# A change to a kernel

A Trainium2 kernel in raw Bass. Each change is traced through the code before it is run; then its result is given, and at the end why.

## The inputs

From the reference program:

~~~python
kernel_name = 'mk_macaron_d4_jaxref_r8_46a4c3'
~~~

The reference program's inputs, by name, type and shape:

~~~text
L0_attn_x: float32 [2, 1024, 128]
L0_attn_log_A: float32 [128]
L0_attn_B_w: float32 [128, 128]
L0_attn_B_b: float32 [128]
L0_attn_C_w: float32 [128, 128]
L0_attn_C_b: float32 [128]
L0_ffn_cn_w1: float32 [128, 128]
L0_ffn_cn_b1: float32 [128]
L0_ffn_cn_w2: float32 [128, 64]
L0_ffn_cn_b2: float32 [64]
L0_ffn_cn_w3: float32 [64, 32]
L0_ffn_cn_b3: float32 [32]
L0_ffn_cn_w4: float32 [32, 1]
L0_ffn_cn_b4: float32 [1]
L0_ffn_gc_w1: float32 [128, 64]
L0_ffn_gc_b1: float32 [64]
L0_ffn_gc_w2: float32 [64, 32]
L0_ffn_gc_b2: float32 [32]
L0_ffn_gc_w3: float32 [32, 1]
L0_ffn_gc_b3: float32 [1]
L0_ffn_adaptive_range: float32 [1]
L1_attn_Wq: float32 [128, 128]
L1_attn_bq: float32 [128]
L1_attn_Wk: float32 [128, 128]
L1_attn_bk: float32 [128]
L1_attn_Wv: float32 [128, 128]
L1_attn_bv: float32 [128]
L1_attn_Wo: float32 [128, 128]
L1_attn_bo: float32 [128]
L1_ffn_router_w: float32 [128, 8]
L1_ffn_up_w: float32 [7, 128, 512]
L1_ffn_gate_w: float32 [7, 128, 512]
L1_ffn_down_w: float32 [7, 512, 128]
L1_ffn_shared_up_w: float32 [128, 512]
L1_ffn_shared_gate_w: float32 [128, 512]
L1_ffn_shared_down_w: float32 [512, 128]
L2_attn_norm_w: float32 [128]
L2_attn_norm_b: float32 [128]
L2_attn_qkv_w: float32 [384, 128]
L2_attn_qkv_b: float32 [384]
L2_attn_proj_w: float32 [128, 128]
L2_attn_proj_b: float32 [128]
L2_ffn_w1_w: float32 [512, 128]
L2_ffn_w1_s: float32 [512]
L2_ffn_w2_w: float32 [512, 128]
L2_ffn_w2_s: float32 [512]
L2_ffn_h1_w: float32 [512, 512]
L2_ffn_h1_s: float32 [512]
L2_ffn_h2_w: float32 [512, 512]
L2_ffn_h2_s: float32 [512]
L2_ffn_w3_w: float32 [128, 512]
L2_ffn_w3_s: float32 [128]
L3_attn_norm1_w: float32 [128]
L3_attn_norm2_w: float32 [128]
L3_attn_g_wq: float32 [128, 128]
L3_attn_g_kv_down: float32 [128, 32]
L3_attn_g_k_up: float32 [32, 32]
L3_attn_g_v_up: float32 [32, 32]
L3_attn_g_wo: float32 [128, 128]
L3_attn_l_wq: float32 [128, 128]
L3_attn_l_wk: float32 [128, 32]
L3_attn_l_wv: float32 [128, 32]
L3_attn_l_wo: float32 [128, 128]
L3_ffn_Wg: float32 [128, 32]
L3_ffn_W1: float32 [32, 128, 64]
L3_ffn_W2: float32 [32, 64, 128]
L3_ffn_W3: float32 [32, 128, 64]
L3_ffn_Ws1: float32 [128, 128]
L3_ffn_Ws2: float32 [128, 128]
L3_ffn_Ws3: float32 [128, 128]
~~~

## The kernel

This version passes the check below. Parts that the changes do not touch are left out, as marked.

~~~python
from contextlib import ExitStack
import numpy as np
import concourse.bass as bass
from concourse import mybir
ALU = mybir.AluOpType
ACT = mybir.ActivationFunctionType
AX = mybir.AxisListType
F32 = mybir.dt.float32
BF16 = mybir.dt.bfloat16
U16 = mybir.dt.uint16
I32 = mybir.dt.int32
P = 128
D = 128
NB, T = 2, 1024
N = NB * T
NT = N // P
CH = 512
# ... lines 18 to 20 left out
def columns(widths):
    at, out = 0, {}
    for name, w in widths:
        out[name] = (at, w)
        at += w
    return out, at
# ... lines 27 to 64 left out
        self.psum = ctx.enter_context(nc.psum_tensor("psum", [P, 8, CH], F32))
# ... lines 66 to 167 left out
def coupling_stage(core, w0, w0_in, tag):
# ... lines 169 to 174 left out
    with ExitStack() as ctx:
# ... lines 176 to 201 left out
        def bank(layer, c, odd):
# ... lines 203 to 207 left out
        def _(v):
# ... lines 209 to 215 left out
            for b in range(NB):
                v.wait_ge(ln.xnT_ready, NC // NB * (b + 1))
                v.tensor_reduce(ctx_sum[:, b:b + 1], core.xnT[:, b * T:(b + 1) * T], AX.X, ALU.add).then_inc(sum_ready, 1)
# ... lines 219 to 360 left out
def top1_stage(core, w1, w1_in, dram_experts, sorted_x, sorted_y, scattered, gathered, call, tag):
# ... lines 362 to 372 left out
    with ExitStack() as ctx:
# ... lines 374 to 378 left out
        most = core.sb(ctx, tag + "most", [P, NT])
# ... lines 380 to 424 left out
        def reach(eng, sem, count):
            if not isinstance(count, int) or count > 0:
                eng.wait_ge(sem, count)
# ... lines 428 to 436 left out
        def _(sp):
# ... lines 438 to 442 left out
            def load(pair, odd):
                reach(sp, turn_pe, pair * 2 + odd - 1)
# ... lines 445 to 460 left out
        def _(g):
# ... lines 462 to 468 left out
            for t in range(NT):
                at = bass.IndirectOffsetOnAxis(ap=place_out[:, t:t + 1], axis=0)
                g.indirect_dma_start(routed[:, t, :], None, sorted_y, at).then_inc(gathered[t], 16)
        @block.scalar
        def _(act):
# ... lines 474 to 477 left out
            def gate(n, odd):
                reach(act, hid_ready, n - 1)
                act.wait_ge(gate_pe, n + 1)
                act.activation(silu[:, odd, :], core.psum[:, GATE[odd], :], ACT.Silu).then_inc(silu_ready, 1)
            def step(pair, odd, parts):
# ... lines 483 to 485 left out
                if 1 in parts:
                    reach(act, down_pe, k + DOWN0 - 2)
# ... lines 488 to 495 left out
        def _(pe):
# ... lines 497 to 503 left out
            def shared_up(n0, c, j):
                n = n0 + j
                xc = core.xnT[:, c * CH:(c + 1) * CH]
                reach(pe, silu_ready, n - 1)
                pe.matmul(core.psum[:, GATE[n % 2], :], shared[:, GATE_AT + j * P:GATE_AT + (j + 1) * P], xc, start=True, stop=True).then_inc(gate_pe, 1)
                reach(pe, hid_ready, n - 1)
                pe.matmul(core.psum[:, UP[n % 2], :], shared[:, UP_AT + j * P:UP_AT + (j + 1) * P], xc, start=True, stop=True).then_inc(up_pe, 1)
            def shared_down(n0, d, c):
                pe.wait_ge(hid_ready, n0 + HT)
                reach(pe, out_read, d - 1)
# ... lines 514 to 518 left out
            def turn(pair, odd):
                pe.wait_ge(rows_in[odd], pair * 16 + 16)
                reach(pe, rowsT_ready, pair * 2 + odd)
# ... lines 522 to 524 left out
            def weights(e, at, n):
                return experts[:, bass.ds(e, 1), at:at + n].rearrange("p o c -> p (o c)")
            def step(pair, odd, parts):
# ... lines 528 to 536 left out
                if 1 in parts:
                    pe.wait_ge(hid_ready, k + HID0)
                    reach(pe, hidT_ready, k - 1)
# ... lines 540 to 570 left out
        def _(v):
# ... lines 572 to 577 left out
            s.chain(v.tensor_reduce(most[:, :], lp, AX.X, ALU.max))
            v.tensor_tensor(logit[:, :, :], lp, wide(most[:, :]), ALU.subtract).then_inc(shifted, 1)
# ... lines 580 to 582 left out
            s.chain(v.tensor_reduce(most[:, :], first[:, :, :], AX.X, ALU.max))
            v.tensor_tensor(chosen[:, :, :].rearrange("p e t -> p t e"), first[:, :, :], wide(most[:, :]), ALU.is_equal).then_inc(chosen_ready, 1)
            v.wait_ge(exps, 1)
            s.chain(v.tensor_reduce(total[:, :], prob[:, :, :], AX.X, ALU.add))
# ... lines 587 to 593 left out
            s.did(v.tensor_reduce(count[:, :], in_tile, AX.X, ALU.add))
# ... lines 595 to 606 left out
            s.chain(v.tensor_reduce(place[:, :], taken[:, :, :].rearrange("p e t -> p t e"), AX.X, ALU.add))
# ... lines 608 to 611 left out
            s.chain(v.tensor_reduce(owner[:, :], passed[:, :, :].rearrange("p e b -> p b e"), AX.X, ALU.add))
# ... lines 613 to 632 left out
            def step(pair, odd, parts):
                k = pair * 2 + odd
                if 0 in parts:
                    turned(k + 1, 1 - odd)
                    reach(v, hidT_pe, k - 1)
# ... lines 638 to 755 left out
    def __init__(self, core, ctx, tag, src, dst, rms=False, eps=LN_EPS):
# ... lines 757 to 824 left out
class Split:
# ... lines 826 to 851 left out
    def sync(self, sp, c, i):
        n = 2 * c + i
        b, at = divmod(c * CH, T)
        sp.wait_ge(self.part_ready, self.PARTS * (n + 1))
        dst = self.scratch[i][:, b, :, at:at + CH].rearrange("p r t -> r p t")
# ... lines 857 to 861 left out
HEADS, HD = 16, 8
def rope_project_stage(core, w3, w3_in, v_all, scratch, tag):
# ... lines 864 to 868 left out
    with ExitStack() as ctx:
# ... lines 870 to 891 left out
        def _(pe):
# ... lines 893 to 900 left out
                pe.wait_ge(heads_ready, t + 1)
                for i in range(2):
                    ins = pe.transpose(core.psum[:, T_BANK[i], (t % TPC) * P:(t % TPC + 1) * P], heads[:, t % 2, i, :], core.c("ident"))
                    if t % TPC == TPC - 1:
                        ins.then_inc(sp_.heads_pe, 1)
                    elif i == 1:
                        ins.then_inc(turned, 1)
            for t in range(NT):
                pe.wait_ge(ln.xnT_ready, t // TPC + 1)
                if t >= 2:
                    pe.wait_ge(cos_step, 2 * (t - 1))
                    pe.wait_ge(v_ready, t - 1)
                xt = core.xnT[:, t * P:(t + 1) * P]
                for bank, name, bias, n in ((QK_BANK, "qk", "qk_b", QK), (V_BANK, "v", "v_b", D)):
                    pe.matmul(core.psum[:, bank[t % 2], 0:n], w("ones", 1), w(bias, 1), start=True, stop=False)
                    ins = pe.matmul(core.psum[:, bank[t % 2], 0:n], xt, w(name), start=False, stop=True)
                ins.then_inc(qk_pe, 1)
                if t:
                    turn(t - 1)
            turn(NT - 1)
        @block.scalar
        def _(act):
            act.wait_ge(w3_in, 16)
            for c in range(NC):
                ln.scalar(act, c)
            for t in range(NT):
                act.wait_ge(qk_pe, t + 1)
                act.activation(v_all[:, t, :], core.psum[:, V_BANK[t % 2], 0:D], ACT.Copy).then_inc(v_ready, 1)
                if t % TPC == 1 and t > TPC:
                    for i in range(2):
                        sp_.scalar(act, t // TPC - 1, i, core.psum[:, T_BANK[i], :])
            for i in range(2):
                sp_.scalar(act, NC - 1, i, core.psum[:, T_BANK[i], :])
        @block.vector
        def _(v):
            v.wait_ge(w3_in, 16)
            ln.vector(v)
            def table(name, t):
                a, n = L1_COLS[name]
                tab = w3[:, a + (t % (T // P)) * HD:a + (t % (T // P)) * HD + HD]
                return tab.unsqueeze(1).unsqueeze(1).broadcast_to([P, 2, HEADS, HD])
            def four(a):
                return a.rearrange("p i (h d) -> p i h d", d=HD)
            for t in range(NT):
                ps = core.psum[:, QK_BANK[t % 2], :].rearrange("p (i r f) -> p i r f", i=2, r=2)
                v.wait_ge(qk_pe, t + 1)
                if t:
                    v.wait_ge(heads_ready, t)
                v.tensor_tensor(four(cosed[:, :, :]), four(ps[:, :, 0, :]), table("cos", t), ALU.mult).then_inc(cos_step, 1)
                v.tensor_tensor(four(sined[:, :, :]), four(ps[:, :, 1, :]), table("sin", t), ALU.mult).then_inc(cos_step, 1)
                v.wait_ge(cos_step, 2 * t + 2)
                if t >= 2:
                    u = t - 2
                    v.wait_ge(turned, u // TPC * (TPC - 1) + min(u % TPC + 1, TPC - 1))
                    if u // TPC * TPC + TPC - 1 == u:
                        v.wait_ge(sp_.heads_pe, 2 * (u // TPC + 1))
                v.tensor_tensor(heads[:, t % 2, :, :], cosed[:, :, :], sined[:, :, :], ALU.add).then_inc(heads_ready, 1)
                if t % TPC == 1 and t > TPC:
                    for i in range(2):
                        sp_.vector(v, t // TPC - 1, i, core.psum[:, T_BANK[i], :])
            for i in range(2):
                sp_.vector(v, NC - 1, i, core.psum[:, T_BANK[i], :])
def attend_stage(core, masks, masks_in, v_all, scratch, kv_heads, guard, w_out, w_out_in, b_out, out, tag):
    nc = core.nc
    PARTS = Split.PARTS
    PAIRS = PARTS ** 2
    ROWS = PAIRS * HD
    KROWS = ROWS + (PARTS if guard else 0)
    SCALE = HD ** -0.5
    KT = T // P
    G = 4
    GPB = HEADS // G
    GROUPS = NB * GPB
    VH = 1 if kv_heads < HEADS else G
    RING = 4
    STACK = 2 * PAIRS * 16
    EXPS = KT * G
    LEAD = 2
    O_BANK, MAX_BANK = 4, 6
    units = [(hh, qt, lo, min(lo + CH, (qt + 1) * P)) for hh in range(G) for qt in range(KT) for lo in range(0, (qt + 1) * P, CH)] if guard else []
# ... lines 981 to 988 stand in the diff
        return [(a, b) for a, b in ((lo, min(hi, CH)), (max(lo, CH), hi)) if a < b]
    def reach(eng, sem, count):
        if not isinstance(count, int) or count > 0:
            eng.wait_ge(sem, count)
    def groups(eng, step):
        lead = LEAD if guard else 0
        step(0, True)
        with eng.Fori(1, GROUPS - lead) as n:
            step(n, True)
        for n in range(GROUPS - lead, GROUPS):
            step(n, False)
    with ExitStack() as ctx:
        qs = core.sb(ctx, tag + "qs", [KROWS, RING, G, T], BF16)
        ks = core.sb(ctx, tag + "ks", [96, RING, VH, T], BF16)
        vslot = core.sb(ctx, tag + "vslot", [P, KT, VH, 32])
        probs = core.sb(ctx, tag + "probs", [P, 2, G, T])
        o = core.sb(ctx, tag + "o", [P, T])
        otok = core.sb(ctx, tag + "otok", [P, NT, D])
        sums = core.sb(ctx, tag + "sums", [P, KT, G])
        most = core.sb(ctx, tag + "most", [P, G, MAXES])
        least = core.sb(ctx, tag + "least", [P, G, KT])
        rest = core.sb(ctx, tag + "rest", [G * KT, 2, P])
        most_parts = core.sb(ctx, tag + "most_parts", [G * KT, PARTS, P], BF16)
        stack_in = core.sem(ctx, tag + "stack_in")
        started = core.sem(ctx, tag + "started")
        set_up = core.sem(ctx, tag + "set_up")
        ones_set = core.sem(ctx, tag + "ones_set")
        max_pe = core.sem(ctx, tag + "max_pe")
        max_read = core.sem(ctx, tag + "max_read")
        max_turned = core.sem(ctx, tag + "max_turned")
        max_step = core.sem(ctx, tag + "max_step")
        max_in = core.sem(ctx, tag + "max_in")
        vslot_ready = core.sem(ctx, tag + "vslot_ready")
        score_pe = core.sem(ctx, tag + "score_pe")
        probs_ready = core.sem(ctx, tag + "probs_ready")
        pv_pe = core.sem(ctx, tag + "pv_pe")
        o_copied = core.sem(ctx, tag + "o_copied")
        o_turned = core.sem(ctx, tag + "o_turned")
        sums_ready = core.sem(ctx, tag + "sums_ready")
        o_ready = core.sem(ctx, tag + "o_ready")
        oT_pe = core.sem(ctx, tag + "oT_pe")
        oT_ready = core.sem(ctx, tag + "oT_ready")
        y_pe = core.sem(ctx, tag + "y_pe")
        y_added = core.sem(ctx, tag + "y_added")
        block = core.block(ctx)
        def flat(bank):
            return core.psum[:, bank:bank + 2, :].rearrange("p b c -> p (b c)")
        def mask(name):
            a, n = MASK_COLS[name]
            return masks[:, a:a + n]
        def stack(tile, rows, n, head, lo, hi):
            return tile[0:rows, bass.ds(n % RING, 1), head, lo:hi].rearrange("r o t -> r (o t)")
        @block.sync
        def _(sp):
            def place(n):
                return n % RING if isinstance(n, int) else sp.snap(n % RING)
            def load(n, slot):
                for i in range(PARTS):
                    for j in range(PARTS):
                        r = (i * PARTS + j) * HD
                        for tile, src, heads in ((qs, scratch[0][i], G), (ks, scratch[1][j], VH)):
                            rows = src.rearrange("b r t -> (b r) t")[bass.ds(n * (heads * HD), heads * HD), :]
                            dst = tile[r:r + HD, bass.ds(slot, 1), :, :].rearrange("r o h t -> r (o h) t")
                            sp.dma_start(dst, rows.rearrange("(h d) t -> d h t", d=HD)).then_inc(stack_in, 16)
            def maximum(n, slot):
                sp.wait_ge(max_step, n * MAX_STEPS + MAX_STEPS)
                for p in range(PARTS):
                    dst = qs[ROWS + p:ROWS + p + 1, bass.ds(slot, 1), :, :].rearrange("r o h (k q) -> r (o h k) q", q=P)
                    sp.dma_start(dst, most_parts[:, p:p + 1, :]).then_inc(max_in, 16)
            if guard:
                sp.wait_ge(ones_set, 1)
            load(0, 0)
            if guard:
                sp.wait_ge(started, 1)
                sp.wait_ge(ones_set, RING)
                load(1, 1)
                maximum(0, 0)
                sp.wait_ge(started, 2)
                load(2, 2)
                maximum(1, 1)
                sp.wait_ge(started, 3)
                load(3, 3)
                with sp.Fori(1, GROUPS - RING + 1) as n:
                    max_slot, slot = place(n + 1), place(n + 3)
                    maximum(n + 1, max_slot)
                    sp.wait_ge(started, n + 3)
                    load(n + 3, slot)
                for n in range(GROUPS - RING + 2, GROUPS):
                    maximum(n, n % RING)
            else:
                with sp.Fori(1, GROUPS) as n:
                    slot = place(n)
                    sp.wait_ge(started, n)
                    load(n, slot)
        @block.gpsimd
        def _(g):
            s = Steps(g, set_up)
            s.chain(g.memset(vslot[:, :, :, :], 0.0))
            s.chain(g.memset(vslot[:, :, :, HD:HD + 1], 1.0))
            def values_of(n):
                src = v_all[:, bass.ds(n // GPB * KT, KT), bass.ds(n % GPB * (VH * HD), VH * HD)].rearrange("p k (h d) -> p k h d", d=HD)
                g.tensor_copy(vslot[:, :, :, 0:HD], src).then_inc(vslot_ready, 1)
            values_of(0)
            with g.Fori(1, GROUPS) as n:
                g.wait_ge(pv_pe, n * KT)
                values_of(n)
        @block.tensor
        def _(pe):
            pe.wait_ge(masks_in, 16)
            def max_unit(n, u):
# ... lines 1099 to 1108 stand in the diff
                if u == 0:
                    ins.then_inc(started, 1)
                if last:
                    ins = pe.matmul(s[:, hi - lo - P:hi - lo], mask("ident"), mask("future_key"), start=False, stop=True)
                ins.then_inc(max_pe, 1)
            def max_turn(n):
                pe.wait_ge(max_step, n * MAX_STEPS + 2)
                pe.transpose(core.psum[0:G * KT, MAX_BANK, 0:P], least[:, :, :].rearrange("p h k -> p (h k)"), core.c("ident")).then_inc(max_turned, 1)
            def scores(n, kt, hh):
                m = kt * G + hh
# ... lines 1119 to 1124 stand in the diff
                s = flat(2 * (m % 2))
                for lo, hi in spans(kt * P, T):
                    ins = pe.matmul(s[:, lo:hi], stack(ks, KROWS, n, hh if VH == G else 0, kt * P, (kt + 1) * P), stack(qs, KROWS, n, hh, lo, hi),
                                    start=True, stop=lo != kt * P)
                if m == 0 and not guard:
                    ins.then_inc(started, 1)
                pe.matmul(s[:, kt * P:(kt + 1) * P], mask("ident"), mask("past_query"), start=False, stop=True).then_inc(score_pe, 1)
            def values(n, kt, part, parts):
                if part == 0:
                    pe.wait_ge(probs_ready, n * EXPS + (kt + 1) * G)
                    if kt == 0:
                        pe.wait_ge(vslot_ready, n + 1)
                        reach(pe, o_ready, n)
                width = (T - kt * P) // parts
                for lo, hi in spans(kt * P + part * width, kt * P + (part + 1) * width):
                    for hh in range(G):
                        ins = pe.matmul(flat(O_BANK)[32 * hh:32 * hh + 32, lo:hi], vslot[:, kt, hh if VH == G else 0, :],
                                        probs[:, kt % 2, hh, lo:hi], start=kt == 0 and lo % CH == 0, stop=kt == KT - 1,
                                        tile_position=(0, 32 * hh), skip_group_check=True)
                if part == parts - 1:
                    ins.then_inc(pv_pe, 1)
            def turn(n):
                pe.wait_ge(o_copied, n + 1)
                for t in range(KT):
                    ins = pe.transpose(flat(O_BANK)[:, t * P:(t + 1) * P], o[:, t * P:(t + 1) * P], core.c("ident"))
                ins.then_inc(o_turned, 1)
            def step(n, ahead):
                later = not (isinstance(n, int) and n == 0)
                last = isinstance(n, int) and n == GROUPS - 1
# ... lines 1154 to 1160 stand in the diff
                        elif hh == 2:
                            if later:
# ... lines 1163 to 1177 stand in the diff
            pe.wait_ge(w_out_in, 16)
            pe.wait_ge(o_ready, GROUPS)
            for c in range(NC):
                if c >= 2:
                    pe.wait_ge(oT_ready, c - 1)
                for t in range(TPC):
                    ins = pe.transpose(core.psum[:, c % 2, t * P:(t + 1) * P], otok[:, TPC * c + t, :], core.c("ident"))
                ins.then_inc(oT_pe, 1)
            for c in range(NC):
                pe.wait_ge(oT_ready, c + 1)
                if c >= 2:
                    pe.wait_ge(y_added, c - 1)
                for t in range(TPC):
                    dst = core.psum[:, 2 + c % 2, t * P:(t + 1) * P]
                    if b_out is not None:
                        pe.matmul(dst, b_out[0], b_out[1], start=True, stop=False)
                    ins = pe.matmul(dst, core.xnT[:, c * CH + t * P:c * CH + (t + 1) * P], w_out, start=b_out is None, stop=True)
                ins.then_inc(y_pe, 1)
        @block.scalar
        def _(act):
            def copy_o(n):
                act.wait_ge(pv_pe, n * KT + KT)
                reach(act, o_turned, n)
                act.activation(o[:, :], flat(O_BANK), ACT.Copy).then_inc(o_copied, 1)
            def step(n, ahead):
                later = not (isinstance(n, int) and n == 0)
                for kt in range(KT):
                    for hh in range(G):
                        m = kt * G + hh
                        if hh == 0:
                            reach(act, pv_pe, n * KT + kt - 1)
                        act.wait_ge(score_pe, n * EXPS + m + 1)
                        act.activation(probs[:, kt % 2, hh, kt * P:T], flat(2 * (m % 2))[:, kt * P:T], ACT.Exp, scale=SCALE).then_inc(probs_ready, 1)
                        if m == 0 and later:
                            copy_o(n - 1)
            groups(act, step)
            copy_o(GROUPS - 1)
            for c in range(NC):
                act.wait_ge(oT_pe, c + 1)
                act.activation(core.xnT[:, c * CH:(c + 1) * CH], core.psum[:, c % 2, :], ACT.Copy).then_inc(oT_ready, 1)
        @block.vector
        def _(v):
            def max_unit(n, u):
# ... lines 1221 to 1227 stand in the diff
                v.tensor_tensor(most[:, :, both:KT], most[:, :, both:KT], most[:, :, KT + both:2 * KT], ALU.max).then_inc(max_step, 1)
                v.wait_ge(max_step, n * MAX_STEPS + 1)
                v.tensor_scalar(least[:, :, :], most[:, :, 0:KT], -1.0, None, ALU.mult).then_inc(max_step, 1)
            def split(n):
                v.wait_ge(max_turned, n + 1)
                reach(v, max_in, n * (PARTS * 16))
                left = core.psum[0:G * KT, MAX_BANK, 0:P]
                for p in range(PARTS):
                    v.tensor_copy(most_parts[:, p, :], left).then_inc(max_step, 1)
                    if p < PARTS - 1:
                        v.wait_ge(max_step, n * MAX_STEPS + 3 + 2 * p)
                        v.tensor_tensor(rest[:, p, :], left, most_parts[:, p, :], ALU.subtract).then_inc(max_step, 1)
                        v.wait_ge(max_step, n * MAX_STEPS + 4 + 2 * p)
                        left = rest[:, p, :]
            def normalise(n):
                v.wait_ge(o_turned, n + 1)
                turned = flat(O_BANK).rearrange("p (t h f) -> p t h f", h=G, f=32)
                v.reciprocal(sums[:, :, :], turned[:, :, :, HD]).then_inc(sums_ready, 1)
                v.wait_ge(sums_ready, n + 1)
                dst = otok[:, bass.ds(n // GPB * KT, KT), bass.ds(n % GPB * (G * HD), G * HD)].rearrange("p t (h d) -> p t h d", d=HD)
                v.tensor_tensor(dst, turned[:, :, :, 0:HD], sums[:, :, :].unsqueeze(3).broadcast_to([P, KT, G, HD]), ALU.mult).then_inc(o_ready, 1)
            def step(n, ahead):
                later = not (isinstance(n, int) and n == 0)
                last = isinstance(n, int) and n == GROUPS - 1
                if later:
                    normalise(n - 1)
                if guard and not last:
                    split(n + 1)
                for slot in range(EXPS):
                    if ahead:
                        for u in unit_range(slot):
                            max_unit(n + LEAD, u)
                if guard and ahead:
                    negate(n + LEAD)
            if guard:
                for slot in range(RING):
# ... lines 1264 to 1273 stand in the diff
                v.wait_ge(y_pe, c + 1)
                tiles = slice(TPC * c, TPC * (c + 1))
                y = core.psum[:, 2 + c % 2, :].rearrange("p (t d) -> p t d", d=D)
                v.tensor_tensor(out[:, tiles, :], out[:, tiles, :], y, ALU.add).then_inc(y_added, 1)
def attend_window_stage(core, masks, masks_in, v_all, scratch, kv_heads, guard, window, w_out, w_out_in, b_out, addends, tag):
    nc = core.nc
    PAIRS = Split.PARTS ** 2
    ROWS = PAIRS * HD
    KROWS = ROWS + (Split.PARTS if guard else 0)
    SCALE = HD ** -0.5
    KT = T // P
    G = 4
    GROUPS = HEADS // G
    VH = 1 if kv_heads < HEADS else G
    STEPS = KT * G
    WIDE = P + window if window else 0
    def spans(kt):
        a, b = kt * P, min(T, kt * P + WIDE) if window else T
        return [(lo, hi) for lo, hi in ((a, min(b, CH)), (max(a, CH), b)) if lo < hi]
    with ExitStack() as ctx:
        qs = core.sb(ctx, tag + "qs", [KROWS, HEADS, T], BF16)
        ks = core.sb(ctx, tag + "ks", [96, kv_heads, T], BF16)
        vslot = core.sb(ctx, tag + "vslot", [P, KT, VH, 32])
        probs = core.sb(ctx, tag + "probs", [P, 2, G, WIDE or T])
        o = core.sb(ctx, tag + "o", [P, T])
        otok = core.sb(ctx, tag + "otok", [P, NT, D])
        sums = core.sb(ctx, tag + "sums", [P, KT, G])
        most = core.sb(ctx, tag + "most", [P, HEADS, KT])
        mostT = core.sb(ctx, tag + "mostT", [P, 2, P])
        most_parts = core.sb(ctx, tag + "most_parts", [P, Split.PARTS, P], BF16)
        stack_in = core.sem(ctx, tag + "stack_in")
        stack_free = core.sem(ctx, tag + "stack_free")
        set_up = core.sem(ctx, tag + "set_up")
        max_pe = core.sem(ctx, tag + "max_pe")
        max_read = core.sem(ctx, tag + "max_read")
        max_turned = core.sem(ctx, tag + "max_turned")
        max_step = core.sem(ctx, tag + "max_step")
        max_in = core.sem(ctx, tag + "max_in")
        vslot_ready = core.sem(ctx, tag + "vslot_ready")
        score_pe = core.sem(ctx, tag + "score_pe")
        probs_ready = core.sem(ctx, tag + "probs_ready")
        pv_pe = core.sem(ctx, tag + "pv_pe")
        o_copied = core.sem(ctx, tag + "o_copied")
        o_turned = core.sem(ctx, tag + "o_turned")
        sums_ready = core.sem(ctx, tag + "sums_ready")
        o_ready = core.sem(ctx, tag + "o_ready")
        oT_pe = core.sem(ctx, tag + "oT_pe")
        oT_ready = core.sem(ctx, tag + "oT_ready")
        y_pe = core.sem(ctx, tag + "y_pe")
        y_added = core.sem(ctx, tag + "y_added")
        block = core.block(ctx)
        O_BANK, T_BANK = 4, 6
        SCORES = 1 if window else G
        if window:
            assert 2 * WIDE <= CH
        def flat(bank):
            return core.psum[:, bank:bank + 2, :].rearrange("p b c -> p (b c)")
        def mask(name):
            a, n = MASK_COLS[name]
            return masks[:, a:a + n]
        @block.sync
        def _(sp):
            sp.wait_ge(set_up, 1)
            with sp.Fori(0, NB) as b:
                sp.wait_ge(stack_free, b + 1)
                for i in range(Split.PARTS):
                    for j in range(Split.PARTS):
                        r = (i * Split.PARTS + j) * HD
                        for tile, src in ((qs, scratch[0][i]), (ks, scratch[1][j])):
                            sp.dma_start(tile[r:r + HD, :, :], src[bass.ds(b, 1), :, :].rearrange("o (h d) t -> (o d) h t", d=HD)).then_inc(stack_in, 16)
                if guard:
                    sp.wait_ge(max_step, b * 6 + 6)
                    for p in range(Split.PARTS):
                        dst = qs[ROWS + p:ROWS + p + 1, :, :].rearrange("o h (k q) -> o (h k) q", q=P)
                        sp.dma_start(dst, most_parts[:, p:p + 1, :]).then_inc(max_in, 16)
        @block.gpsimd
        def _(g):
            s = Steps(g, set_up)
            s.chain(g.memset(ks[64:96, :, :], 1.0))
            s.chain(g.memset(vslot[:, :, :, :], 0.0))
# ... lines 1354 to 1361 left out
        def _(pe):
            pe.wait_ge(masks_in, 16)
            pe.sem_inc(pv_pe, 1)
            with pe.Fori(0, NB) as b:
                if guard:
                    with pe.Fori(0, HEADS) as h:
                        pe.wait_ge(stack_in, b * (2 * PAIRS * 16) + 2 * PAIRS * 16)
                        for qt in range(KT):
                            pe.wait_ge(max_read, (b * HEADS + h) * KT + max(qt, 1))
                            s = flat(2 * (qt % 2))
                            q = qs[0:ROWS, bass.ds(h, 1), qt * P:(qt + 1) * P].rearrange("r o t -> r (o t)")
                            for lo in range(0, (qt + 1) * P, CH):
                                hi = min(lo + CH, (qt + 1) * P)
                                k = ks[0:ROWS, bass.ds(h, 1), lo:hi].rearrange("r o t -> r (o t)")
                                pe.matmul(s[:, lo:hi], q, k, start=True, stop=hi < (qt + 1) * P)
                            pe.matmul(s[:, qt * P:(qt + 1) * P], mask("ident"), mask("future_key"), start=False, stop=True).then_inc(max_pe, 1)
                    pe.wait_ge(max_step, b * 6 + 1)
                    pe.transpose(core.psum[:, T_BANK, 0:P], most[:, :, :].rearrange("p h k -> p (h k)"), core.c("ident")).then_inc(max_turned, 1)
                with pe.Fori(0, GROUPS) as g:
# ... lines 1381 to 1384 left out
                    def scores(kt):
                        for hh in range(G):
# ... lines 1387 to 1391 left out
                            for lo, hi in spans(kt):
                                q = qs[0:KROWS, bass.ds(g * G + hh, 1), lo:hi].rearrange("r o t -> r (o t)")
                                if window:
                                    at = (hh % 2) * WIDE - kt * P
                                    dst = core.psum[:, 2 * (m % 2) + hh // 2, at + lo:at + hi]
                                    pe.matmul(dst, k, q, start=(hh % 2 == 0 and lo == kt * P), stop=False, skip_group_check=True)
                                else:
                                    pe.matmul(flat(2 * (m % 2))[:, lo:hi], k, q, start=True, stop=lo != kt * P)
                            if window:
                                wd = spans(kt)[-1][1] - kt * P
                                at = (hh % 2) * WIDE
                                ins = pe.matmul(core.psum[:, 2 * (m % 2) + hh // 2, at:at + wd], mask("ident"), mask("band")[:, 0:wd],
# ... lines 1404 to 1408 left out
                    def values(kt):
# ... lines 1410 to 1413 left out
                        for lo, hi in spans(kt):
                            fresh = kt == 0 or bool(window and lo == CH and kt * P < CH)
                            off = kt * P if window else 0
                            for hh in range(G):
                                ins = pe.matmul(flat(O_BANK)[32 * hh:32 * hh + 32, lo:hi], vslot[:, kt, hh if VH == G else 0, :],
                                                probs[:, kt % 2, hh, lo - off:hi - off], start=fresh, stop=kt == KT - 1,
# ... lines 1420 to 1473 left out
        def _(v):
            v.sem_inc(max_read, 1)
            v.sem_inc(o_copied, 1)
            v.sem_inc(o_ready, 1)
            with v.Fori(0, NB) as b:
                if guard:
                    with v.Fori(0, HEADS) as h:
                        for qt in range(KT):
                            v.wait_ge(max_pe, (b * HEADS + h) * KT + qt + 1)
                            v.tensor_reduce(most[:, bass.ds(h, 1), qt], flat(2 * (qt % 2))[:, 0:(qt + 1) * P], AX.X, ALU.max).then_inc(max_read, 1)
                    def step(ins, k):
                        ins.then_inc(max_step, 1)
                        if k < 6:
                            v.wait_ge(max_step, b * 6 + k)
                    v.wait_ge(max_read, b * (HEADS * KT) + HEADS * KT + 1)
                    m2 = most[:, :, :].rearrange("p h k -> p (h k)")
# ... lines 1490 to 1517 left out
def channels_stage(core, w4, w4_in, tag):
    nc = core.nc
    SCALE = 1.0 / T ** 0.5
    KT = T // P
# ... lines 1522 to 1525 left out
    with ExitStack() as ctx:
# ... lines 1527 to 1532 left out
        most = core.sb(ctx, tag + "most", [P, NB])
# ... lines 1534 to 1591 left out
        def _(act):
# ... lines 1593 to 1597 left out
            for b in range(NB):
                act.wait_ge(most_ready, b + 1)
                act.activation(prob[:, b, :], core.psum[:, S_BANK[b], 0:D], ACT.Exp, bias=most[:, b:b + 1], scale=SCALE,
# ... lines 1601 to 1605 left out
        def _(v):
# ... lines 1607 to 1611 left out
            for b in range(NB):
                v.wait_ge(score_pe, b + 1)
                s.chain(v.tensor_reduce(most[:, b:b + 1], core.psum[:, S_BANK[b], 0:D], AX.X, ALU.max))
                v.tensor_scalar(most[:, b:b + 1], most[:, b:b + 1], -SCALE, None, ALU.mult).then_inc(most_ready, 1)
# ... lines 1616 to 1628 left out
def top4_stage(core, w5, w5_in, select, select_in, dram_experts, tag):
# ... lines 1630 to 1632 left out
    SLOTS = 2
# ... lines 1634 to 1636 left out
    with ExitStack() as ctx:
# ... lines 1638 to 1645 left out
        most = core.sb(ctx, tag + "most", [P, NT])
# ... lines 1647 to 1653 left out
        slot = [core.sb(ctx, f"{tag}slot{s}", [P, 3, P]) for s in range(SLOTS + 1)]
# ... lines 1655 to 1686 left out
        def _(sp):
            for s in range(SLOTS):
                sp.sem_inc(slot_free[s], 1)
            sp.dma_start(slot[SLOTS][:, :, :], dram_experts[PAIRS]).then_inc(slot_in[SLOTS], 16)
            with sp.Fori(0, PAIRS // SLOTS) as i:
                for s in range(SLOTS):
                    sp.wait_ge(slot_free[s], i + 1)
                    sp.dma_start(slot[s][:, :, :], dram_experts[bass.ds(i * SLOTS + s, 1), :, :, :].rearrange("e p j d -> (e p) j d")).then_inc(slot_in[s], 16)
# ... lines 1695 to 1716 left out
        def _(pe):
# ... lines 1718 to 1753 left out
            shared = slot[SLOTS]
# ... lines 1755 to 1761 left out
            with pe.Fori(0, PAIRS // SLOTS) as i:
                def at(k):
                    s, c = divmod(k, NC)
                    return i * STEPS + NC + k, s, c
                def drop(k):
                    n, s, c = at(k)
                    down(n, k % 2, slot[s], c)
# ... lines 1769 to 1771 left out
                for k in range(STEPS):
                    n, s, c = at(k)
                    if c == 0:
                        pe.wait_ge(slot_in[s], i * 16 + 16)
                    up(n, slot[s], c, i * SLOTS + s)
# ... lines 1777 to 1780 left out
        def _(v):
# ... lines 1782 to 1787 left out
            s.chain(v.tensor_reduce(most[:, :], lp, AX.X, ALU.max))
            v.tensor_tensor(logit[:, :, :], lp, wide(most[:, :]), ALU.subtract).then_inc(shifted, 1)
# ... lines 1790 to 1796 left out
            s.chain(v.tensor_reduce(places[:, :], above[:, :, :], AX.X, ALU.add))
# ... lines 1798 to 1806 left out
            s.chain(v.tensor_reduce(total[:, :], prob[:, :, :], AX.X, ALU.add))
# ... lines 1808 to 1841 left out
def gqa_project_stage(core, w5, w5_in, v_all, scratch, kind, tag):
# ... lines 1843 to 1851 left out
    with ExitStack() as ctx:
# ... lines 1853 to 1874 left out
        QKV_BANK, LAT_BANK, T_BANK = (0, 1), (2, 3), (4, 5)
# ... lines 1876 to 1885 left out
        def _(pe):
# ... lines 1887 to 1905 left out
            for t in range(NT):
# ... lines 1907 to 1911 left out
                bank = core.psum[:, QKV_BANK[t % 2], :]
                if kind == "l":
                    ins = pe.matmul(bank[:, 0:2 * QK + VW], xt, w("l_qkv"), start=True, stop=True)
                else:
                    pe.wait_ge(latent_ready, t // TPC + 1)
                    lt = latent[:, t * P:(t + 1) * P]
                    pe.matmul(bank[:, 0:D], xt, w("g_q"), start=True, stop=True)
                    pe.matmul(bank[:, QK:QK + D], xt, w("g_qr"), start=True, stop=True)
                    pe.matmul(bank[:, D:QK], lt, w("g_k", LATENT), start=True, stop=True)
                    ins = pe.matmul(bank[:, QK + D:2 * QK + VW], lt, w("g_krv", LATENT), start=True, stop=True)
# ... lines 1922 to 1946 left out
        def _(v):
# ... lines 1948 to 1954 left out
            def split(c):
                for i, n in enumerate((D, VW)):
                    v.wait_ge(sp_.heads_pe, 2 * c + i + 1)
                    sp_.vector(v, c, i, core.psum[0:n, T_BANK[i], :])
            for c in range(NC):
                for k in range(TPC):
# ... lines 1961 to 1968 left out
                    if k == 2 and c:
                        split(c - 1)
# ... lines 1971 to 1974 left out
                s.chain(v.tensor_reduce(mean[:, :, :], square[:, :, :].rearrange("p t (h d) -> p t h d", d=HD), AX.X, ALU.add))
# ... lines 1976 to 1984 left out
            split(NC - 1)
# ... lines 1986 to 1998 left out
        core = Core(nc, ctx)
# ... lines 2000 to 2050 left out
def packed(cols, width, parts):
    out = np.zeros((P, width), np.float32)
    for name, a in parts.items():
        at, w = cols[name]
        a = np.asarray(a)
        if a.ndim == 1:
            a = a[:, None] if w == 1 else np.broadcast_to(a[None, :], (P, w))
        out[:a.shape[0], at:at + a.shape[1]] = a
    return out
def bfloat16_bits(constants):
    return np.ascontiguousarray(constants, dtype=np.float32).view(np.uint16)[:, 1::2]
def laid_out(i):
    eye = np.eye(P, dtype=np.float32)
    q = P // 4
    twist = np.zeros((P, P), np.float32)
    for dst, src, sign in ((0, 2, 1), (1, 3, -1), (2, 0, -1), (3, 1, 1)):
        twist[src * q:(src + 1) * q, dst * q:(dst + 1) * q] = sign * np.eye(q)
    i = {k: np.asarray(v) for k, v in i.items()}
    def rep(v, n=P):
        return np.broadcast_to(v.reshape(1, -1), (n, v.size))
    a = {"x": i["L0_attn_x"].reshape(N, D)}
    a["const"] = packed(CONST_COLS, CONST_W, {
        "ident": eye, "twist": twist, "first8": np.broadcast_to(np.arange(8, 0, -1, dtype=np.float32), (P, 8)),
        "earlier": np.triu(np.ones((P, P)), 1), "ones": np.ones((P, P)), "block_start": P * np.broadcast_to(np.arange(NT + 8), (P, NT + 8))})
    a["w0"] = packed(L0_COLS, L0_W, {
        "cn_w1": i["L0_ffn_cn_w1"], "cn_w2": i["L0_ffn_cn_w2"], "cn_w3": i["L0_ffn_cn_w3"],
        "cn_w4": np.broadcast_to(i["L0_ffn_cn_w4"], (32, P)),
        "gc_w1": i["L0_ffn_gc_w1"], "gc_w2": i["L0_ffn_gc_w2"], "gc_w3": np.broadcast_to(i["L0_ffn_gc_w3"], (32, P)),
# ... lines 2079 to 2082 left out
    def hidden(w, shared):
        both = np.concatenate([w, shared[None]])
        return both.reshape(8, P, 4, P)
    down = np.concatenate([i["L1_ffn_down_w"], i["L1_ffn_shared_down_w"][None]]).reshape(8, 4, P, P).transpose(0, 2, 1, 3)
    a["experts1"] = np.concatenate([hidden(i["L1_ffn_gate_w"], i["L1_ffn_shared_gate_w"]),
                                    hidden(i["L1_ffn_up_w"], i["L1_ffn_shared_up_w"]), down], axis=2)
    a["w1"] = i["L1_ffn_router_w"]
    def half_turned(wT):
        return np.roll(wT.reshape(-1, HEADS, HD), HD // 2, axis=2).reshape(wT.shape)
    def rope_tables(base, interleaved):
        f32 = np.float32
        inv = f32(1.0) / np.power(f32(base), np.arange(0, HD, 2, dtype=f32) / f32(HD))
        angle = np.arange(T, dtype=f32)[:, None] * inv[None, :].astype(f32)
        cos, sin = np.cos(angle), np.sin(angle)
        if interleaved:
            both = [np.stack(z, axis=-1).reshape(T, HD) for z in ((cos, cos), (-sin, sin))]
        else:
            both = [np.concatenate(z, axis=-1) for z in ((cos, cos), (-sin, sin))]
# ... lines 2101 to 2104 left out
    a["w3"] = packed(L1_COLS, L1_W, {
        "qk": np.concatenate([wq, half_turned(wq), wk, half_turned(wk)], axis=1),
        "qk_b": np.concatenate([bq, half_turned(bq[None])[0], bk, half_turned(bk[None])[0]])[None],
        "v": wv, "v_b": i["L1_attn_bv"][None], "o": wo, "o_b": i["L1_attn_bo"][None], "ones": np.ones((1, P), np.float32), "cos": cos, "sin": sin})
    p, f = np.arange(P)[:, None], np.arange(P + 32)[None, :]
    NEVER = -1e30
    a["masks"] = bfloat16_bits(packed(MASK_COLS, MASK_W, {
        "ident": eye, "future_key": np.where(f[:, :P] > p, NEVER, 0), "past_query": np.where(f[:, :P] < p, NEVER, 0),
        "band": np.where((f >= p) & (f - p < 32), 0, NEVER)}))
# ... lines 2114 to 2117 left out
    pairs = np.stack([cols(i["L3_ffn_W1"]), cols(i["L3_ffn_W3"]), i["L3_ffn_W2"].reshape(E3 // 2, P, D)], axis=2)
    shared = np.stack([i["L3_ffn_Ws1"], i["L3_ffn_Ws3"], i["L3_ffn_Ws2"]], axis=1)[None]
    a["experts3"] = np.concatenate([pairs, shared])
    e, col = np.arange(3 * E3)[:, None] % E3, np.arange(E3 // 2 * P)[None, :]
# ... lines 2122 to 2126 left out
    a["w5"] = packed(L3_COLS, L3_W, {
        "router": i["L3_ffn_Wg"], "g_q": i["L3_attn_g_wq"], "g_qr": turned(i["L3_attn_g_wq"]), "g_down": i["L3_attn_g_kv_down"],
        "g_k": gk, "g_krv": np.concatenate([turned(gk), gv], axis=1), "g_o": i["L3_attn_g_wo"],
        "l_qkv": np.concatenate([lq, lk, turned(lq), turned(lk), i["L3_attn_l_wv"]], axis=1), "l_o": i["L3_attn_l_wo"],
        "gcos": gcos, "gsin": gsin, "lcos": lcos, "lsin": lsin, "norm1": i["L3_attn_norm1_w"], "norm2": i["L3_attn_norm2_w"]})
    qkvT, qkv_b = i["L2_attn_qkv_w"].T, i["L2_attn_qkv_b"]
    a["w4"] = packed(L2A_COLS, L2A_W, {
        "qkT": qkvT[:, :256], "vT": qkvT[:, 256:], "projT": i["L2_attn_proj_w"].T, "qk_b": qkv_b[None, :256], "proj_b": i["L2_attn_proj_b"][None],
        "ones": np.ones((1, P), np.float32), "v_b": qkv_b[256:], "norm_w": i["L2_attn_norm_w"], "norm_b": i["L2_attn_norm_b"]})
# ... lines 2136 to 2141 left out
    return {k: np.ascontiguousarray(v) for k, v in a.items()}
# ... lines 2143 to 2152 left out
~~~

## The check

Each version is built for the chip and then run in the instruction-level simulator with its race detector on. The run must end, and the outputs must be finite and agree with the reference within bounds. A version can fail by a data race, a semaphore race, a deadlock, NaN or inf, wrong values, a read of memory that it has not written, or a refusal by the build. The simulator fills memory that was never written with NaN and refuses most reads of bytes that still belong to an earlier tile.

## Change 1, to the kernel above

~~~diff
--- before.py
+++ after.py
@@ -981,8 +981,14 @@
     UNITS = len(units)
     MAXES = 2 * KT
     MAX_STEPS = 2 * PARTS + 1
-    weight = np.cumsum([KT - kt + 1 if kt else 0 for kt in range(KT) for _ in range(G)])
-    upto = [int(round(UNITS * w / weight[-1])) for w in weight]
+    FIRST = 3
+    upto = [max(0, slot + 1 - FIRST) * UNITS // (EXPS - FIRST) for slot in range(EXPS)]
+    AHEAD_BANKS = (6, 7, 0, 1, 2, 3)
+    TURN_AT = len(AHEAD_BANKS) - 1
+    def max_bank(n, u):
+        if isinstance(n, int) and n < LEAD:
+            return AHEAD_BANKS[(LEAD * UNITS - 1 - (n * UNITS + u)) % len(AHEAD_BANKS)], len(AHEAD_BANKS)
+        return MAX_BANK + (u + 1) % 2, 2
     def unit_range(slot):
         return range(upto[slot - 1] if slot else 0, upto[slot])
     def spans(lo, hi):
@@ -1099,10 +1105,11 @@
                 hh, qt, lo, hi = units[u]
                 if u == 0:
                     pe.wait_ge(stack_in, n * STACK + STACK)
-                reach(pe, max_read, n * UNITS + u - 1)
-                if u == 1:
+                bank, again = max_bank(n, u)
+                reach(pe, max_read, n * UNITS + u + 1 - again)
+                if u == (TURN_AT if again > 2 else 1):
                     reach(pe, max_step, n * MAX_STEPS - 3)
-                s = core.psum[:, MAX_BANK + (u + 1) % 2, :]
+                s = core.psum[:, bank, :]
                 last = hi == (qt + 1) * P
                 ins = pe.matmul(s[:, 0:hi - lo], stack(qs, ROWS, n, hh, qt * P, (qt + 1) * P), stack(ks, ROWS, n, hh if VH == G else 0, lo, hi),
                                 start=True, stop=not last)
@@ -1119,6 +1126,8 @@
                 if m == 0:
                     if guard:
                         pe.wait_ge(max_in, n * (PARTS * 16) + PARTS * 16)
+                        if isinstance(n, int) and n == 0:
+                            pe.wait_ge(max_read, LEAD * UNITS)
                     else:
                         pe.wait_ge(stack_in, n * STACK + STACK)
                 reach(pe, probs_ready, n * EXPS + m - 1)
@@ -1154,7 +1163,11 @@
                 for kt in range(KT):
                     for hh in range(G):
                         scores(n, kt, hh)
+                        mine = list(unit_range(kt * G + hh)) if ahead else []
                         if kt:
+                            for u in mine[:1]:
+                                max_unit(n + LEAD, u)
+                            mine = mine[1:]
                             values(n, kt - 1, hh, G)
                         elif hh == 0 and later:
                             values(n - 1, KT - 1, 0, 1)
@@ -1163,15 +1176,14 @@
                                 turn(n - 1)
                             if guard and not last:
                                 max_turn(n + 1)
-                        if ahead:
-                            for u in unit_range(kt * G + hh):
-                                max_unit(n + LEAD, u)
+                        for u in mine:
+                            max_unit(n + LEAD, u)
             if guard:
                 for n in range(LEAD):
                     for u in range(UNITS):
+                        if n and u == TURN_AT:
+                            max_turn(n - 1)
                         max_unit(n, u)
-                    if n < LEAD - 1:
-                        max_turn(n)
             groups(pe, step)
             values(GROUPS - 1, KT - 1, 0, 1)
             turn(GROUPS - 1)
@@ -1221,7 +1233,9 @@
                 hh, qt, lo, hi = units[u]
                 v.wait_ge(max_pe, n * UNITS + u + 1)
                 at = qt if lo == 0 else KT + qt
-                v.tensor_reduce(most[:, hh:hh + 1, at], core.psum[:, MAX_BANK + (u + 1) % 2, 0:hi - lo], AX.X, ALU.max).then_inc(max_read, 1)
+                if u == 0:
+                    reach(v, max_step, n * MAX_STEPS - MAX_STEPS + 2)
+                v.tensor_reduce(most[:, hh:hh + 1, at], core.psum[:, max_bank(n, u)[0], 0:hi - lo], AX.X, ALU.max).then_inc(max_read, 1)
             def negate(n):
                 v.wait_ge(max_read, n * UNITS + UNITS)
                 both = KT // 2
@@ -1264,10 +1278,10 @@
                     v.memset(ks[64:96, slot, :, :], 1.0).then_inc(ones_set, 1)
                 for n in range(LEAD):
                     for u in range(UNITS):
+                        if n and u == TURN_AT:
+                            split(n - 1)
                         max_unit(n, u)
                     negate(n)
-                    if n < LEAD - 1:
-                        split(n)
             groups(v, step)
             normalise(GROUPS - 1)
             for c in range(NC):
~~~

### Trace

1. Diff in order.
 - Constants: `upto` now linear after `FIRST = 3`; new `AHEAD_BANKS`, `TURN_AT` = 5 and `max_bank(n, u)`.
 - PE `max_unit`: bank from `max_bank`; the `max_read` count becomes `n * UNITS + u + 1 - again`; the `max_step` wait moves to u=5 for the prologue groups.
 - `scores`: for n = 0, m = 0, an added wait on `max_read` at `LEAD * UNITS`.
 - PE `step`: the first unit of a slot goes before `values` when kt > 0.
 - PE prologue: `max_turn(0)` moves to just before unit (1,5).
 - Vector `max_unit`: new `max_step` wait at u=0; bank from `max_bank`.
 - Vector prologue: `split(0)` moves to just before unit (1,5).

2. Numbers. KT=8, G=4, EXPS=32, GROUPS=8, LEAD=2. Each head has 4 query tiles of one unit and 4 of two, so 12 units, and UNITS=48. `MAX_STEPS = 2 * PARTS + 1` agrees with the code: `negate` increments twice, and `split` PARTS copies plus PARTS-1 subtractions. The 96-row `ks`, with ones from row 64, suits PARTS=3: ROWS=72, KROWS=75, MAX_STEPS=7, STACK=288.

3. Does `upto` cover every unit once? Slots 0 to 2 give 0. Slot 3 gives 48//29=1, slot 4 gives 96//29=3, and slot 31 gives 29*48//29=48. It is monotonic with at most two units per slot. PE and vector both take `unit_range`, in rising order. Complete.

4. Do the six prologue banks recycle safely? With g = n*48+u, the index is (95-g)%6. g=0 has 5, bank 3; g=5 has 0, bank 6; g=6 has 5, bank 3 again. Unit g waits for `max_read` of g-5, which means units 0 to g-6 are read, and g-6 is the previous user of that bank. At g=6 the count is 1; at g=48 it is 43; at g=95 it is 90. `max_read` comes only from the vector reduces, in unit order. The vector reads `max_bank(n, u)[0]`, the same function, after `max_pe` reaches g+1. No bank is shared by two engines at once.

5. Does `max_turn(0)` collide in bank 6? Users of bank 6 have g ≡ 5 mod 6: g=47 is unit (0,47), and g=53 is unit (1,5). The transpose precedes (1,5) on the PE and waits for `max_step` 2. That is the end of `negate(0)`, whose first line waits for `max_read` 48, so (0,47) has been read. Units g=48 to 52 sit in banks 3, 2, 1, 0, 7.
 Unit (1,5) then waits for `max_step` 1*7-3=4. The steps are 1, 2 from negate, 3 the first copy, and 4 the subtraction reading PSUM; later parts read `rest`, except that the p=1 copy already uses `rest[:, 0, :]`. All PSUM reads of the transpose are finished by 4. The wait also covers n=0, u=5, where the count is -3 and `reach` skips it; bank 6 holds nothing there. Ordered.

6. Is `most` overwritten while `negate(0)` reads it? Previously `split(0)` sat between. Now unit (1,0) follows `negate(0)` directly on the vector queue, and the Trainium skill warns that VectorE program order does not by itself make dependent accesses safe. The new `reach(v, max_step, n * MAX_STEPS - MAX_STEPS + 2)` gives 2 at n=1: both negate instructions have completed. At n=2 it gives 9, which is `negate(1)`. At n=0 it is -5 and skipped. Units 1 onward follow that wait.

7. Is `least` overwritten under the transpose? `negate(1)` writes it after `split(0)`, which begins with `v.wait_ge(max_turned, 1)`. `max_step` order remains negate(0), split(0), negate(1), split(1), so the 3, 4, 5 and 6 waits inside `split(0)` and 8 inside `negate(1)` keep one meaning. All increments come from one engine.

8. Could the prologue deadlock? Vector: ones, 48 units, negate(0), units (1,0) to (1,4), split(0). PE: 48 units, (1,0) to (1,4), `max_turn(0)`, then waits for 4. Unit (1,0) needs `stack_in` 576; SP issues `load(1, 1)` after `started` 1 and `ones_set` 4, before `maximum(0, 0)`. `maximum(0, 0)` waits for `max_step` 7, which split(0) delivers. SP then waits for `started` 2, already given by (1,0). No cycle.

9. The hand-over to step 0. The last prologue units are g=90 to 95 in banks 3, 2, 1, 0, 7, 6. `scores(0,0,0)` writes banks 0 and 1, and the next writes 2 and 3. `pe.wait_ge(max_read, LEAD * UNITS)` is 96, so every prologue unit is read. Bank pair 4, 5 is not in `AHEAD_BANKS`.
 Units of n=2 return to two banks: (2,0) uses bank 7 and waits for 95, and g=94 is the 95th read. (2,1) uses bank 6, waits for 96 and `max_step` 11, the PSUM-reading subtraction of `split(1)`. `max_turn(1)` at slot 2 waits for 9, hence after g=95 was read. Holds.

10. Middle trip, n=3 in the `Fori`. `n + LEAD` is not an int, so both engines choose 6 and 7. Slot 2 issues `max_turn(4)` to bank 6; slot 3 issues unit (5,0) in bank 7; its wait is 5*48-1=239, met because `negate(4)` consumed 240 earlier and split follows. Slot 4 issues scores, (5,1), then `values(3, 0, 0, 4)`, then (5,2). (5,1) waits for 5*7-3=32, from `split(4)`. The vector reaches that after `normalise(2)`, fed by `turn(2)`; the old lines put that turn at hh=2, before `max_turn`.
 Unit-before-`values` adds a PE dependence on the vector. The vector units need only `max_pe`, and `normalise` needs slot-2 work, so nothing waits on the delayed `values`. ScalarE's `pv_pe` need at kt=1 is for an older tile.
 Steps 6 and 7 have `ahead` False: `mine` is empty.

11. Does the earlier `started` free a ring slot too soon? `started` n+3 comes from unit (n+2,0), now slot 3 of step n rather than slot 4. `load(n+3)` overwrites group n-1's slot. Its score matmuls precede on the PE, and matmuls complete in program order by the Trainium skill; `values` reads `probs` and `vslot`, not the ring. Safe.

12. Accumulation bits: unit matmuls with `start=True` touch only 6 and 7 in the loop, while the open `values` group is in 4 and 5. A unit is at most 512 columns, one bank. In the prologue nothing else is open.

13. Earlier use of banks 0 to 3 at block start: the previous stage's readers are ordered by the block boundary, whose code is left out. The same boundary orders GpSimd's `v_all` reads, which wait for no semaphore of the `v_all` writes here, and unit 0 also waits for SP's scratch loads.
 With `guard` false, UNITS=0, the list is empty and `max_bank` is never called.

14. Forecast: no fault found. The riskiest access is `max_turn(0)` into bank 6 between units (0,47) and (1,5); it closes with `max_step` 2 before and 4 after. The next riskiest, scores over prologue banks, closes with the wait for 96. The version should pass.

Verdict before the run: it passes the check (chance of passing: 93 in 100).

### Result

The version passed the check.

## Why change 1 passed

A near version failed with a data race:

~~~text
RaceCondition: Single-core race (core 0)
WRITE(a1_most) without proper synchronization with prior op READ(a1_most) which is DVE instruction #574, but this WRITE is only synchronized with DVE instructions through #573.
Prior Instruction I-6082 : DVE TensorScalarPtr wait:S[a1_max_step]>=1 out=[dt.float32@a1_least_set:[[32, 128], [1, 32]]] in=[dt.float32@a1_most_set:[[64, 128], [16, 4], [1, 8]], -1] op0=AluOpType.mult reverse0=False op1=AluOpType.bypass reverse1=False apply_transpose=False is_tensor_scalar_addr=False is_scalar_tensor_tensor=False is_tensor_tensor_scan=False negate_second_output=False  update:S[a1_max_step]++1
[cut]
~~~

From that version to this one:

~~~diff
--- before.py
+++ after.py
@@ -1234,4 +1234,6 @@
                 v.wait_ge(max_pe, n * UNITS + u + 1)
                 at = qt if lo == 0 else KT + qt
+                if u == 0:
+                    reach(v, max_step, n * MAX_STEPS - MAX_STEPS + 2)
                 v.tensor_reduce(most[:, hh:hh + 1, at], core.psum[:, max_bank(n, u)[0], 0:hi - lo], AX.X, ALU.max).then_inc(max_read, 1)
             def negate(n):
~~~

The weak place is the `most` tile when the prologue passes from group 0 to group 1. `negate(0)` ends with a `tensor_scalar` that reads `most[:, :, 0:KT]`. The next vector work is now unit (1,0), whose `tensor_reduce` writes `most[:, 0:1, 0]`.

Before the change, `split(0)` stood between them. Its `v.wait_ge(max_turned, n + 1)` needed the PE transpose, and that transpose waits for `max_step` 2, so the read had finished. Moving `split` to `u == TURN_AT` leaves units (1,0) to (1,4) ahead of it.

The added `reach(v, max_step, n * MAX_STEPS - MAX_STEPS + 2)` restores the order. At n=1 the count is 2, the second increment of `negate(0)`, carried by that `tensor_scalar`.

The near version differs only by these two lines. Its message names the read: `TensorScalarPtr wait:S[a1_max_step]>=1`, which is n=0, with `least` as output. The WRITE is not identified; it is likely unit (1,0). It was synchronised only through #573, while the reader is #574.

The deciding rule comes from the message: the vector engine's program order does not order a write after an earlier read. The Trainium skill's VectorE page measures stale read-after-write without a semaphore; it states no measurement of this write-after-read, so the effect on a chip is not run.

The trace in hindsight. Step 6 decided it: it asked whether `most` is overwritten under `negate(0)` and closed with the count 2, the line the near version lacks.

Step 10 is false in two phrases. "nothing waits on the delayed `values`": ScalarE's `reach(act, pv_pe, n * KT + kt - 1)` needs n*8+1 at kt=2, which the kt=0 `values` increments; no cycle follows. "need only `max_pe`": at u=0 the vector unit also waits for `max_step`, 5*7-7+2=30 for group 5, from `negate(4)`.

The remaining numbers recount correctly. Step 13 rested on the left-out block boundary; the pass shows only that the simulator met no race there.

To carry over. When a block moves away from between a reader and a later writer of one tile on the same engine, check whether a wait inside it ordered the two, and which line now makes sure of the reader's completion.
